# A change to a kernel

A Trainium2 kernel in raw Bass. Each change is traced through the code before it is run; then its result is given, and at the end why.

## The inputs

The reference program's inputs, by name, type and shape:

~~~text
x: float32 [256, 512]
src: int32 [8192]
dst: int32 [8192]
edge_attr_512: float32 [8192, 512]
node_vec1: float32 [256, 1]
L0_gnn_gcn_W: float32 [7, 512, 512]
L0_gnn_gcn_b: float32 [7, 512]
L0_gnn_norm_g: float32 [7, 512]
L0_gnn_norm_b: float32 [7, 512]
L0_gnn_vn_emb: float32 [512]
L0_gnn_vn_W1: float32 [6, 512, 512]
L0_gnn_vn_b1: float32 [6, 512]
L0_gnn_vn_g: float32 [6, 512]
L0_gnn_vn_beta: float32 [6, 512]
L0_gnn_vn_W2: float32 [6, 512, 512]
L0_gnn_vn_b2: float32 [6, 512]
L1_gnn_f_w1: float32 [64, 16]
L1_gnn_f_b1: float32 [16]
L1_gnn_f_w2: float32 [16, 16]
L1_gnn_f_b2: float32 [16]
L1_gnn_s1_w: float32 [4, 16, 512]
L1_gnn_s1_b: float32 [4, 512]
L1_gnn_b1_w: float32 [4, 16, 512]
L1_gnn_b1_b: float32 [4, 512]
L1_gnn_wq: float32 [4, 512, 512]
L1_gnn_bq: float32 [4, 512]
L1_gnn_wk: float32 [4, 512, 512]
L1_gnn_bk: float32 [4, 512]
L1_gnn_wv: float32 [4, 512, 512]
L1_gnn_bv: float32 [4, 512]
L1_gnn_wo: float32 [4, 512, 512]
L1_gnn_bo: float32 [4, 512]
L1_gnn_s2_w: float32 [4, 16, 512]
L1_gnn_s2_b: float32 [4, 512]
L1_gnn_b2_w: float32 [4, 16, 512]
L1_gnn_b2_b: float32 [4, 512]
L1_gnn_m_w1: float32 [4, 512, 512]
L1_gnn_m_b1: float32 [4, 512]
L1_gnn_m_w2: float32 [4, 512, 512]
L1_gnn_m_b2: float32 [4, 512]
L2_gnn_wc: float32 [512, 512]
L2_gnn_wn: float32 [512, 512]
L2_gnn_bias: float32 [512]
L3_gnn_path_coeffs: float32 [64]
L3_gnn_path_indices: int32 [64, 3]
~~~

## The kernel

This version passes the check below. Parts that the changes do not touch are left out, as marked.

~~~python
from contextlib import ExitStack
import concourse.bass as bass
import concourse.mybir as mybir
import numpy as np
F32 = mybir.dt.float32
BF16 = mybir.dt.bfloat16
I32 = mybir.dt.int32
ALU = mybir.AluOpType
ACT = mybir.ActivationFunctionType
AX = mybir.AxisListType
P = 128
N = 256
NT = N // P
D = 512
CT = D // P
# ... lines 16 to 19 left out
HEADS = 4
DH = D // HEADS
NF = 32
NC = 16
SEGS, EXT, PATHS = 16, 32, 64
SIZES = [10, 14, 14, 14, 12]
GROUPS = len(SIZES)
TG = max(SIZES)
# ... lines 28 to 43 stand in the diff
BY_ACT = 3
# ... lines 45 to 50 stand in the diff
DEN_SCALE = float(2.0 ** 40)
DEN_SHIFT = float(40 * np.log(2.0))
DEN_TINY = float(2.0 ** -60)
TWO_PI = 2 * np.pi
PI_A = 6.28125
PI_B = float(np.floor((TWO_PI - PI_A) * 2 ** 24) / 2 ** 24)
PI_C = float(TWO_PI - PI_A - PI_B)
# ... lines 58 to 61 left out
def column_table():
    at, col = {}, 0
    for name, n in COL_A + COL_B:
        at[name] = col
        col += CT * n
    return at, CT * sum(n for _, n in COL_A), CT * sum(n for _, n in COL_B)
# ... lines 68 to 71 left out
class Steps:
    def __init__(self, eng, sem):
        self.eng, self.sem, self.base, self.n = eng, sem, 0, 0
    def link(self, ins):
        self.mark(ins)
        self.await_marked()
    def mark(self, ins):
        self.n += 1
        ins.then_inc(self.sem, 1)
    def await_marked(self):
        self.eng.wait_ge(self.sem, self.base + self.n)
    def enter(self, it, per):
        self.outer, self.start, self.per = self.base, self.base + self.n, per
        self.base, self.n = it * per + self.start, 0
    def leave(self, times):
        assert self.n == self.per, self.n
        self.base, self.n = self.start, self.per * times
def gnn_stack_kernel(nc, A, out):
    COL, NCOL_A, NCOL_B = column_table()
    ctx = ExitStack()
    with ctx:
        def sb(name, shape, dt=F32):
            return ctx.enter_context(nc.sbuf_tensor(name, shape, dt))
        def sem(name):
            return ctx.enter_context(nc.semaphore(name))
        PS = ctx.enter_context(nc.psum_tensor("PS", [P, 8, 512], F32))
        def chunks(bank):
            return PS[:, bank:bank + 2, :].rearrange("p b (c n) -> p (b c) n", n=N)
        GW = TG * D
        big = sb("big", [P, 5 * GW])
        part = [big[:, i * GW:(i + 1) * GW].rearrange("p (j d) -> p j d", j=TG) for i in range(5)]
# ... lines 103 to 105 left out
        R = big[:, 3 * GW:3 * GW + 10 * 1024]
        spare = big[:, 3 * GW + 10 * 1024:5 * GW]
# ... lines 108 to 113 left out
        x = sb("x", [P, NT, D])
        h = sb("h", [P, NT, D])
        xn = sb("xn", [P, NT, D])
# ... lines 117 to 133 left out
        tail = sb("tail", [P, 8 * D])
        brow = tail[:, 0:4 * D]
        tabw = tail[:, 4 * D:6 * D].rearrange("q (i d) -> q i d", i=2)
        prod = tail[:, 0:RING * TG * EXT].rearrange("p (r j u) -> p r j u", r=RING, u=EXT)
        assert RING * TG * EXT <= 4 * D
        assert RING * TG * EXT + TG * P <= 8 * D
        prods = [tail[:, RING * TG * EXT:RING * TG * EXT + TG * P].rearrange("p (j q) -> p j q", q=P), sb("prods1", [P, TG, P])]
        hotd_xn = xn[:, :, :].rearrange("p t (i n) -> p (t i) n", n=N)
# ... lines 142 to 154 stand in the diff
        dst_f = sb("dst_f", [P, ET])
        dst_n = sb("dst_n", [P, ET])
        iota_f = sb("iota_f", [P, N])
        iota_b = sb("iota_b", [P, N], BF16)
        iota_p = sb("iota_p", [P, NT])
# ... lines 160 to 166 left out
        ident = sb("ident", [P, P])
# ... lines 168 to 173 left out
        zero, ln_tiny, den_shift, one, ln_eps = (consts[:, i:i + 1] for i in range(5))
# ... lines 175 to 212 left out
        path = sb("path", [1, (PATHS + AHEAD) * 4], I32)
        path_raw = sb("path_raw", [1, PATHS * 3], I32)
        coef = sb("coef", [P, PATHS])
        x_in, edges_in, par_in, gb_in = map(sem, ["x_in", "edges_in", "par_in", "gb_in"])
        noise_in, path_in, path_clear = map(sem, ["noise_in", "path_in", "path_clear"])
        w_in = [sem(f"w_in{i}") for i in range(6)]
        tabw_in = [sem(f"tabw_in{i}") for i in range(2)]
        x2_in = [sem(f"x2_in{g}") for g in range(GROUPS)]
        x1_in = [sem(f"x1_in{g}") for g in range(GROUPS)]
        h_kept = sem("h_kept")
        out_done = sem("out_done")
        zeroed, consts_set, edges_f, hot_ready, src_squared, src_hot, hot_used, cnt_set, cntT_done, cntT_set = map(
            sem, ["zeroed", "consts_set", "edges_f", "hot_ready", "src_squared", "src_hot", "hot_used", "cnt_set",
                  "cntT_done", "cntT_set"])
        par_turned, cols_set = map(sem, ["par_turned", "cols_set"])
        angle_set, emb_set, cond_a, cond_z, cond_e, cond_s, cond_b, cond_set = map(
            sem, ["angle_set", "emb_set", "cond_a", "cond_z", "cond_e", "cond_s", "cond_b", "cond_set"])
        st_set, ln_var, ln_est, ln_out, tr_done, yT_done = map(
            sem, ["st_set", "ln_var", "ln_est", "ln_out", "tr_done", "yT_done"])
        bias_added = sem("bias_added")
        dve_step, act_step, pool_step = sem("dve_step"), sem("act_step"), sem("pool_step")
        b1_in, hT_ready, vn_hidden, vn_var, vn_est, vn_act, vn_half, vn_set = map(
            sem, ["b1_in", "hT_ready", "vn_hidden", "vn_var", "vn_est", "vn_act", "vn_half", "vn_set"])
        indeg_done, md_ready, mdT_done, ex_ready, mex_ready, den_done, num_done, rec_est, z_ready, conv_done = map(
            sem, ["indeg_done", "md_ready", "mdT_done", "ex_ready", "mex_ready", "den_done", "num_done",
                  "rec_est", "z_ready", "conv_done"])
        tab_done, tab_ready, y_ready, yT_ready, q_done, k_done, v_done, q_ready, k_ready, v_ready = map(
            sem, ["tab_done", "tab_ready", "y_ready", "yT_ready", "q_done", "k_done", "v_done", "q_ready", "k_ready",
                  "v_ready"])
        sc_done, smax_ready, exp_ready, p_ready, pT_done, pT_act, pT_dve, o_done, o_ready, proj_done = map(
            sem, ["sc_done", "smax_ready", "exp_ready", "p_ready", "pT_done", "pT_act", "pT_dve", "o_done", "o_ready",
                  "proj_done"])
        up_done, up_ready, down_done = map(sem, ["up_done", "up_ready", "down_done"])
# ... lines 246 to 259 stand in the diff
        def rows(ap):
            return ap.rearrange("(c p) n -> p c n", p=P)
        def one_row(ap):
            return ap.rearrange("(a n) -> a n", a=1)
        def nodes(ap):
            return ap.rearrange("(t p) d -> p t d", p=P)
        @block.sync
        def _(sp):
            def load_w(i, weight, bias):
                sp.dma_start(wbuf[i], rows(weight)).then_inc(w_in[i], 16)
                if bias is not None:
                    sp.dma_start(bias_of(i), spread(one_row(bias))).then_inc(w_in[i], 16)
            def spread(row):
                return row.to_broadcast([P, D])
            def load_tab(i, b):
                ws, bs, wb, bb = [("s1_w", "s1_b", "b1_w", "b1_b"), ("s2_w", "s2_b", "b2_w", "b2_b")][i]
                for g in range(4):
                    weight, bias = ((ws, bs), (wb, bb))[g // 2]
                    sp.dma_start(tabw[32 * g:32 * g + NC, i, :], A["L1_gnn_" + weight][b, :, :]).then_inc(tabw_in[i], 16)
                    sp.dma_start(tabw[32 * g + NC:32 * g + NC + 1, i, :],
                                 A["L1_gnn_" + bias][bass.ds(b, 1), :]).then_inc(tabw_in[i], 16)
            sp.dma_start(src_i[:], A["src"].rearrange("(p t) -> p t", t=ET)).then_inc(edges_in, 16)
            sp.dma_start(dst_i[:], A["dst"].rearrange("(p t) -> p t", t=ET)).then_inc(edges_in, 16)
            sp.dma_start(emb, A["node_vec1"].rearrange("n a -> a n").to_broadcast([2 * NF, N])).then_inc(noise_in, 16)
            sp.dma_start(fw1[:], A["L1_gnn_f_w1"]).then_inc(noise_in, 16)
            sp.dma_start(fw2[:], A["L1_gnn_f_w2"]).then_inc(noise_in, 16)
            sp.dma_start(fb[:, 0:1], A["L1_gnn_f_b1"].rearrange("(n a) -> n a", a=1)).then_inc(noise_in, 16)
            sp.dma_start(fb[:, 1:2], A["L1_gnn_f_b2"].rearrange("(n a) -> n a", a=1)).then_inc(noise_in, 16)
            sp.dma_start(x[:], nodes(A["x"])).then_inc(x_in, 16)
            for tile, names in ((par_a, COL_A), (par_b, COL_B)):
                r = 0
                for name, n in names:
                    full = ("L1_gnn_" if name in ("bq", "bk", "m_b1") else "L0_gnn_") + name
                    a = A[full]
# ... lines 294 to 296 left out
            sp.dma_start(path_raw[:], A["L3_gnn_path_indices"].rearrange("(a k) c -> a (k c)", a=1)).then_inc(path_in, 16)
            sp.dma_start(coef[:], one_row(A["L3_gnn_path_coeffs"]).to_broadcast([P, PATHS])).then_inc(path_in, 16)
            load_w(0, A["L0_gnn_gcn_W"][0], A["L0_gnn_gcn_b"][0])
            load_w(1, A["L0_gnn_vn_W1"][0], None)
            load_w(2, A["L0_gnn_vn_W2"][0], None)
            sp.dma_start(b1_rows, A["L0_gnn_vn_b1"].rearrange("(a l) d -> a (l d)", a=1)).then_inc(b1_in, 16)
            for k, name in enumerate(("norm_g", "norm_b")):
                sp.dma_start(gb[:, k, :], A["L0_gnn_" + name][LAYERS - 1:LAYERS, :].to_broadcast([P, D])).then_inc(gb_in, 16)
            load_w(5, A["L1_gnn_wv"][0], A["L1_gnn_bv"][0])
            load_w(3, A["L1_gnn_wq"][0], None)
            load_w(4, A["L1_gnn_wk"][0], None)
            load_tab(0, 0)
            load_tab(1, 0)
            def edge_group(g):
# ... lines 311 to 318 stand in the diff
                sp.dma_start(wbuf[0], rows(A["L0_gnn_gcn_W"][bass.ds(l, 1)].rearrange("a k n -> (a k) n"))).then_inc(w_in[0], 16)
                sp.dma_start(bias_of(0), spread(A["L0_gnn_gcn_b"][bass.ds(l, 1), :])).then_inc(w_in[0], 16)
            with sp.Fori(1, LAYERS - 1) as l:
                conv_weights(l)
                sp.wait_ge(vn_hidden, l)
                sp.dma_start(wbuf[1], rows(A["L0_gnn_vn_W1"][bass.ds(l, 1)].rearrange("a k n -> (a k) n"))).then_inc(w_in[1], 16)
                sp.wait_ge(vn_half, l * 2)
                sp.dma_start(wbuf[2], rows(A["L0_gnn_vn_W2"][bass.ds(l, 1)].rearrange("a k n -> (a k) n"))).then_inc(w_in[2], 16)
            conv_weights(LAYERS - 1)
            sp.wait_ge(vn_hidden, LAYERS - 1)
            load_w(1, A["L1_gnn_m_w1"][0], None)
            sp.wait_ge(vn_half, (LAYERS - 1) * 2)
            load_w(2, A["L1_gnn_m_w2"][0], A["L1_gnn_m_b2"][0])
            sp.wait_ge(conv_done, 2 * LAYERS)
            sp.wait_ge(bias_added, LAYERS)
            load_w(0, A["L1_gnn_wo"][0], A["L1_gnn_bo"][0])
            def w_at(name, b):
                return rows(A["L1_gnn_" + name][bass.ds(b, 1)].rearrange("a k n -> (a k) n"))
            with sp.Fori(0, BLOCKS - 1) as b:
# ... lines 338 to 346 left out
                sp.dma_start(bias_of(5), spread(A["L1_gnn_bv"][bass.ds(b + 1, 1), :])).then_inc(w_in[5], 16)
# ... lines 348 to 352 left out
                sp.dma_start(bias_of(0), spread(A["L1_gnn_bo"][bass.ds(b + 1, 1), :])).then_inc(w_in[0], 16)
# ... lines 354 to 358 left out
                sp.dma_start(bias_of(2), spread(A["L1_gnn_m_b2"][bass.ds(b + 1, 1), :])).then_inc(w_in[2], 16)
            sp.wait_ge(q_done, 2 * BLOCKS)
            load_w(3, A["L2_gnn_wn"], None)
            sp.wait_ge(v_done, 2 * BLOCKS)
            sp.wait_ge(v_ready, 2 * BLOCKS)
            load_w(5, A["L2_gnn_wc"], A["L2_gnn_bias"])
            for t in range(NT):
                sp.wait_ge(h_ready, t + 1)
                sp.dma_start(nodes(h_rows)[:, t, :], h[:, t, :]).then_inc(h_kept, 16)
# ... lines 368 to 374 stand in the diff
            sp.wait_ge(final, 2)
            sp.dma_start(nodes(out)[:, 1, :], x[:, 1, :]).then_inc(out_done, 16)
            sp.wait_ge(out_done, 32)
        @block.gpsimd
        def _(pool):
            pool.memset(ident[:], 0.0).then_inc(zeroed, 1)
            pool.memset(ones[:], 1.0).then_inc(consts_set, 1)
            pool.memset(consts[:, 0:1], 0.0).then_inc(consts_set, 1)
            pool.memset(consts[:, 1:2], DEN_TINY).then_inc(consts_set, 1)
            pool.memset(consts[:, 2:3], DEN_SHIFT).then_inc(consts_set, 1)
            pool.memset(one, 1.0).then_inc(consts_set, 1)
            pool.memset(minus_half[:], -0.5).then_inc(consts_set, 1)
            pool.memset(ln_eps, LN_EPS).then_inc(consts_set, 1)
            pool.memset(condT[:], 1.0).then_inc(consts_set, 1)
            pool.iota(iota_f[:], pattern=[[1, N]], base=0, channel_multiplier=0,
                      allow_small_or_imprecise_dtypes=True).then_inc(consts_set, 1)
            pool.iota(iota_b[:], pattern=[[1, N]], base=0, channel_multiplier=0,
# ... lines 392 to 406 stand in the diff
                pool.memset(freq[half, 2:3], float(np.pi / 2) * k).then_inc(consts_set, 1)
            pool.wait_ge(zeroed, 1)
            pool.wait_ge(consts_set, CONSTS - 1)
            pool.affine_select(out=ident[:], in_=ident[:], compare_op=ALU.not_equal, fill=1.0, base=0,
                               pattern=[[-1, P]], channel_multiplier=1).then_inc(consts_set, 1)
            steps = Steps(pool, pool_step)
            link = steps.link
            pool.wait_ge(consts_set, CONSTS)
            pool.wait_ge(noise_in, 16 * 5)
            link(pool.tensor_scalar(freq[:, 0:1], freq_i[:], float(np.float32(TWO_PI / 16)), None, ALU.mult))
            link(pool.tensor_scalar(emb, emb, freq[:, 0:1], None, ALU.mult))
            link(pool.tensor_scalar(turns, emb, float(1 / TWO_PI), freq[:, 1:2], ALU.mult, ALU.add))
            link(pool.tensor_scalar(turns, turns, ROUND, None, ALU.add))
            link(pool.tensor_scalar(turns, turns, -ROUND, None, ALU.add))
            for third in (PI_A, PI_B, PI_C):
                link(pool.tensor_scalar(turn_part, turns, third, None, ALU.mult))
                link(pool.tensor_tensor(emb, emb, turn_part, ALU.subtract))
            link(pool.tensor_scalar(turns, emb, freq[:, 2:3], PI_CLIP, ALU.add, ALU.min))
# ... lines 425 to 439 left out
            def zero_sums(g):
                pool.memset(part[SUM_AT[g]][:, ZERO_CUT[1]:SIZES[g], :], 0.0).then_inc(acc_zero, 1)
            def fetch_sources(g):
                for j in range(SIZES[g]):
                    tile = START[g] + j
                    pool.indirect_dma_start(out=part[SOURCE_AT[g]][:, j, :], out_offset=None, in_=h_rows,
                                            in_offset=bass.IndirectOffsetOnAxis(ap=src_i[:, tile:tile + 1], axis=0)
# ... lines 447 to 449 left out
            zero_sums(0)
            inverse_root(LN_L3)
            pool.wait_ge(edges_in, 32)
            pool.wait_ge(h_kept, 16 * NT)
# ... lines 454 to 460 stand in the diff
                    fetch_sources(g + 1)
        @block.scalar
        def _(act):
            steps = Steps(act, act_step)
            def turned(tr):
# ... lines 466 to 468 left out
            def hot_turn(i, first):
                for k in range(HOT - BY_ACT, HOT):
                    if not first:
                        act.wait_ge(hot_used, i * HOT + (k + 1 - HOT))
                    act.activation(hot_s[:, k, :], iota_f[:], ACT.Square,
                                   bias=src_n[:, bass.ds(i * HOT + k, 1)]).then_inc(src_squared, 1)
                for k in range(HOT - BY_ACT, HOT):
                    n = k + 1 - (HOT - BY_ACT)
                    act.wait_ge(src_squared, i * BY_ACT + n)
                    act.activation(hot_s[:, k, :], hot_s[:, k, :], ACT.Relu, bias=one, scale=-1.0).then_inc(src_hot, 1)
            act.preload_act_table_set("natural_log_exp_and_others")
            act.wait_ge(consts_set, CONSTS)
# ... lines 481 to 485 left out
            act.activation(emb, turns, ACT.Sin, bias=zero[0:2 * NF, :]).then_inc(emb_set, 1)
            act.preload_act_table_set("natural_log_exp_and_others")
            act.wait_ge(cond_z, 1)
            act.activation(ce, cz, ACT.Exp, bias=zero[0:NC, :], scale=-1.0).then_inc(cond_e, 1)
            def layer0(l, first):
                for b in turned(l):
                    for c in (2 * b, 2 * b + 1):
                        if first:
                            act.activation(hT[:, c, :], chunks(0)[:, c, :], ACT.Relu, bias=zero).then_inc(hT_ready, 1)
                        else:
                            act.activation(hT[:, c, :], chunks(0)[:, c, :], ACT.Relu,
                                           bias=cols[:, bass.ds(l * CT + (COL["norm_b"] - CT + c), 1)],
                                           scale=cols[:, bass.ds(l * CT + (COL["norm_g"] - CT + c), 1)],
                                           accum_out=hsum[:, c:c + 1]).then_inc(hT_ready, 1)
                for b in range(2):
                    act.wait_ge(mdT_done, l * 2 + (b + 1))
                    act.activation(ex[:, :, b * N:(b + 1) * N], halves(6 + b), ACT.Exp, bias=zero).then_inc(ex_ready, 1)
                for b in range(2):
                    act.wait_ge(den_done, l * 2 + (b + 1))
                    steps.link(act.activation(rec[:, 2 * b:2 * b + 2, :], chunks(0)[:, 2 * b:2 * b + 2, :], ACT.Ln,
                                              bias=ln_tiny, scale=DEN_SCALE))
                    act.activation(rec[:, 2 * b:2 * b + 2, :], rec[:, 2 * b:2 * b + 2, :], ACT.Exp, bias=den_shift,
                                   scale=-1.0).then_inc(rec_est, 1)
# ... lines 509 to 511 left out
            for g in range(4):
                act.activation(condT[32 * g:32 * g + NC, :], PS[0:NC, 7, 0:N], ACT.Identity, bias=fb[:, 1:2]).then_inc(cond_set, 1)
# ... lines 514 to 517 left out
            def table(k, t):
                for part in range(2):
                    act.wait_ge(tab_done, k * 4 + (2 * t + part + 1))
                    act.activation(tab[:, part, t, :], PS[:, 4 + 2 * part + t, :], ACT.Identity,
                                   bias=zero if part else one).then_inc(tab_ready, 1)
            def y_turned(k, bank):
                for t in range(NT):
                    act.wait_ge(yT_done, k * 2 + (t + 1))
                    for i in range(1 + t):
                        some = slice(2 * i, 2 * i + 2) if t else slice(0, CT)
# ... lines 528 to 530 left out
            def block1(b, last):
                y_turned(b * 2, 2)
                for hd in range(HEADS):
                    act.wait_ge(q_done, b * 2 + (hd // 2 + 1))
                    act.activation(qT[:, hd, :], chunks(0)[:, hd, :], ACT.Identity,
                                   bias=cols[:, bass.ds(b * CT + (COL["bq"] + hd), 1)]).then_inc(q_ready, 1)
                for t in range(NT):
                    act.wait_ge(smax_ready, b * 2 + (t + 1))
                    for hd in range(HEADS):
                        k = t * HEADS + hd
                        act.activation(prob[:, t, hd, :], prob[:, t, hd, :], ACT.Exp,
                                       bias=nmax[:, k:k + 1]).then_inc(exp_ready, 1)
                for i in range(2):
                    act.wait_ge(pT_done, b * 4 + (2 * i + 1))
                    act.activation(probT[:, 0, 2 * i:2 * i + 2, :], chunks(4)[:, 2 * i:2 * i + 2, :],
                                   ACT.Copy).then_inc(pT_act, 1)
                for i in range(2):
                    act.wait_ge(o_done, b * 2 + (i + 1))
                    act.activation(oT[:, 2 * i:2 * i + 2, :], chunks(0)[:, 2 * i:2 * i + 2, :], ACT.Copy).then_inc(o_ready, 1)
# ... lines 550 to 552 left out
                for c in range(CT):
                    act.wait_ge(up_done, b * 2 + (c // 2 + 1))
                    act.activation(mT[:, c, :], chunks(2)[:, c, :], ACT.Relu,
                                   bias=cols[:, bass.ds(b * CT + (COL["m_b1"] + c), 1)]).then_inc(up_ready, 1)
                if not last:
# ... lines 558 to 564 left out
            for t in range(NT):
                act.wait_ge(tr_done, TR_L2 * 2 + (t + 1))
                act.activation(hT[:, :, t * P:(t + 1) * P], turned_tile(t), ACT.Relu, bias=zero).then_inc(yT_ready, 1)
            for t in range(NT):
                act.wait_ge(beta_done, t + 1)
                act.activation(v[:, t, :], PS[:, 2 + t, :], ACT.Copy).then_inc(beta_ready, 1)
            def hot(g, j):
                tile = START[g] + j
                act.activation(hotd(j), iota_f[:], ACT.Square, bias=dst_n[:, tile:tile + 1]).then_inc(hot_squared, 1)
                act.wait_ge(hot_squared, tile + 1)
                act.activation(hotd(j), hotd(j), ACT.Relu, bias=one, scale=-1.0).then_inc(hotd_ready, 1)
# ... lines 576 to 605 stand in the diff
                return pe.matmul(o, lhsT, rhs, start=start, stop=stop)
            with pe.Fori(0, ET // HOT) as i:
                for k in range(HOT):
                    pe.wait_ge(hot_ready, i * (2 * HOT - BY_ACT) + (k + 1 + min(k + 1, HOT - BY_ACT)))
                    if k >= HOT - BY_ACT:
                        pe.wait_ge(src_hot, i * BY_ACT + (k + 1 - (HOT - BY_ACT)))
                    for s in range(NT):
                        ins = pe.matmul(PS[:, 2 + s, 0:N], hot_s[:, k, s * P:(s + 1) * P], hot_d[:, k, :],
                                        start=False, stop=True, skip_group_check=True)
                    ins.then_inc(hot_used, 1)
            pe.wait_ge(consts_set, CONSTS)
            pe.wait_ge(par_in, 16 * (len(COL_A) + len(COL_B)))
            pe.transpose(PS[:, 0, 0:NCOL_A], par_a, ident[0:NCOL_A, 0:NCOL_A]).then_inc(par_turned, 1)
            pe.transpose(PS[:, 1, 0:NCOL_B], par_b, ident[0:NCOL_B, 0:NCOL_B]).then_inc(par_turned, 1)
# ... lines 620 to 626 left out
            def turn(tr, ready, value):
                for t in range(NT):
                    pe.wait_ge(ready, value + (t + 1))
                    for c in range(CT):
                        ins = pe.transpose(chunks(0)[:, c, t * P:(t + 1) * P], xn[:, t, c * P:(c + 1) * P], ident[:])
                        if t == NT - 1 and c % 2:
                            ins.then_inc(tr_done, 1)
            def dense(bank, inT, i, done, ready, value):
                for t in range(NT):
                    for c in range(CT):
                        if t == 0 and c % 2 == 0 and ready is not None:
# ... lines 638 to 786 left out
            def turn_tile(t):
                pe.wait_ge(ln_out, OUT_L2 * 2 + (t + 1))
                for c in range(CT):
                    ins = pe.transpose(turned_tile(t)[:, c, :], xn[:, t, c * P:(c + 1) * P], ident[:])
# ... lines 791 to 807 left out
                for t in range(NT):
                    ins = mm(PS[:, 6 + s, :], cntT[:, t, s * P:(s + 1) * P], v[:, t, :], t == 0, t == NT - 1)
                ins.then_inc(gamma_done, 1)
            def add_tile(g, j):
                for t in range(NT):
# ... lines 813 to 846 stand in the diff
            link = steps.link
            carried = []
            def carry():
                carried.append(0)
                dve.memset(idle[0:1, len(carried):len(carried) + 1], 0.0)
            def stats(t, inp):
                return dve.bn_stats(st[:, t, :], inp[:, t, :])
            def aggregate(n, t):
# ... lines 855 to 857 left out
                dve.tensor_scalar(var[:, t:t + 1], mv[:, t, 1:2], LN_EPS, None, ALU.add).then_inc(ln_var, 1)
# ... lines 859 to 866 left out
            def normalise(n, t, inp):
                dve.wait_ge(ln_est, n * 2 + (t + 1))
                dve.tensor_scalar(xn[:, t, :], inp[:, t, :], mv[:, t, 0:1], rstd[:, t:t + 1],
                                  ALU.subtract, ALU.mult).then_inc(ln_out, 1)
            def residual(t, bank, done, value, to):
                dve.wait_ge(done, value + (t + 1))
                link(dve.tensor_tensor(to[:, t, :], PS[:, bank + t, :], to[:, t, :], ALU.add))
                stats(t, to).then_inc(st_set, 1)
            def add_bias(i, to):
                for t in range(NT):
                    ins = dve.tensor_tensor(to[:, t, :], to[:, t, :], bias_of(i), ALU.add)
                ins.then_inc(bias_added, 1)
            dve.memset(path[:], 0).then_inc(path_clear, 1)
# ... lines 880 to 882 left out
            dve.tensor_scalar(dst_n[:], dst_i[:], -1.0, None, ALU.mult).then_inc(edges_f, 1)
            dve.tensor_scalar(src_n[:], src_i[:], -1.0, None, ALU.mult).then_inc(edges_f, 1)
            dve.memset(PS[:, 2:4, :], 0.0).then_inc(edges_f, 1)
            dve.wait_ge(edges_f, 5)
            dve.wait_ge(consts_set, CONSTS)
            def hot(tile, k):
                if k < HOT - BY_ACT:
                    dve.tensor_scalar(hot_s[:, k, :], iota_b[:], src_f[:, bass.ds(tile, 1)], None, ALU.is_equal).then_inc(hot_ready, 1)
                dve.tensor_scalar(hot_d[:, k, :], iota_b[:], dst_f[:, bass.ds(tile, 1)], None, ALU.is_equal).then_inc(hot_ready, 1)
# ... lines 892 to 905 left out
            dve.tensor_copy(cols[:, NCOL_A:], PS[:, 1, 0:NCOL_B]).then_inc(cols_set, 1)
            dve.wait_ge(cols_set, 2)
            dve.wait_ge(path_in, 32)
            dve.wait_ge(path_clear, 1)
            table = path[0:1, :].rearrange("a (r k) -> a r k", k=4)
# ... lines 911 to 928 stand in the diff
                    ins = dve.tensor_tensor_reduce(out=scrap[:, c, :], in0=PS[:, bank, k * P:(k + 1) * P], in1=ident[:],
                                                   scale=1.0, scalar=0.0, op0=ALU.mult, op1=ALU.add, accum_out=into[:, c:c + 1])
                return ins
            dve.wait_ge(cond_a, 1)
            dve.tensor_scalar(cz, PS[0:NC, 6, 0:N], fb[:, 0:1], None, ALU.add).then_inc(cond_z, 1)
            def layer0(l, first):
                layer_norm(l, x if first else h)
                dve.wait_ge(hT_ready, l * CT + CT)
                def par(name, at=0, n=CT):
                    return cols[:, bass.ds(l * CT + (COL[name] - CT + at), n)]
# ... lines 939 to 942 left out
                else:
                    link(dve.tensor_tensor(hmax_b[:], hmax[:], par("vn_b2"), ALU.add))
# ... lines 945 to 948 left out
                    dve.tensor_scalar(vvar[:, 0:1], vmv[:, 1:2], LN_EPS, None, ALU.add).then_inc(vn_var, 1)
                    link(own_columns(VN_HIDDEN, vcen, 0, CT))
                    link(dve.scalar_tensor_tensor(out=vcen[:], in0=vcen[:], scalar=vmv[:, 0:1], in1=par("vn_g"),
                                                  op0=ALU.subtract, op1=ALU.mult))
                    dve.wait_ge(vn_est, l)
                    link(dve.scalar_tensor_tensor(out=vhid[:], in0=vcen[:], scalar=vvar[:, 1:2], in1=par("vn_beta"),
                                                  op0=ALU.mult, op1=ALU.add))
                    dve.tensor_scalar(vhid[:], vhid[:], 0.0, None, ALU.max).then_inc(vn_act, 1)
                for b in range(2):
                    two = slice(2 * b, 2 * b + 2)
                    if first:
                        link(dve.tensor_tensor(vmax[:, two], hmax[:, two], vn[:, two], ALU.add))
                    else:
                        dve.wait_ge(vn_half, l * 2 + (b - 1))
                        link(own_columns(VN_OUT + b, vraw, 2 * b, 2))
                        dve.tensor_tensor(vn[:, two], vraw[:, two], par("vn_b2", 2 * b, 2), ALU.add).then_inc(vn_set, 1)
# ... lines 965 to 973 left out
                def message(b):
                    half = slice(b * N, (b + 1) * N)
                    dve.wait_ge(mdT_done, l * 2 + (b + 1))
                    dve.wait_ge(ex_ready, l * 2 + (b + 1))
                    dve.tensor_tensor(mex[:, :, half], halves(6 + b), ex[:, :, half], ALU.mult).then_inc(mex_ready, 1)
# ... lines 979 to 999 left out
                if first:
# ... lines 1001 to 1011 left out
                    dve.tensor_tensor(cz, cz, ce, ALU.mult).then_inc(cond_s, 1)
# ... lines 1013 to 1043 left out
            for t in range(NT):
                dve.wait_ge(st_set, LN_L1_IN * 2 + (t + 1))
                link(dve.bn_aggr(mv[:, t, :], st[:, t, :]))
                dve.tensor_scalar(var_in[:, t:t + 1], mv[:, t, 1:2], LN_EPS, None, ALU.add).then_inc(ln_var, 1)
                link(dve.tensor_scalar(h[:, t, :], x[:, t, :], mv[:, t, 0:1], 0.0, ALU.subtract, ALU.max))
                stats(t, h).then_inc(st_set, 1)
            def first_var(t):
                dve.wait_ge(st_set, LN_BLOCK * 2 + (t + 1))
                link(dve.bn_aggr(mv[:, t, :], st[:, t, :]))
                dve.scalar_tensor_tensor(out=var[:, t:t + 1], in0=var_in[:, t:t + 1], scalar=ln_eps,
                                         in1=mv[:, t, 1:2], op0=ALU.mult, op1=ALU.add).then_inc(ln_var, 1)
            def cond_norm(k, t, variance=None):
# ... lines 1056 to 1064 left out
                dve.scalar_tensor_tensor(out=xn[:, t, :], in0=xn[:, t, :], scalar=rstd[:, t:t + 1],
                                         in1=tab[:, 1, t, :], op0=ALU.mult, op1=ALU.add).then_inc(y_ready, 1)
            def block1(b, last):
# ... lines 1068 to 1070 left out
                for hd in range(HEADS):
                    dve.wait_ge(k_done, b * 2 + (hd // 2 + 1))
                    dve.tensor_scalar(kT[:, hd, :], chunks(4)[:, hd, :], cols[:, bass.ds(b * CT + (COL["bk"] + hd), 1)],
                                      None, ALU.add).then_inc(k_ready, 1)
                for t in range(NT):
# ... lines 1076 to 1084 left out
                    four = slice(t * HEADS, (t + 1) * HEADS)
                    dve.tensor_scalar(nmax[:, four], smax[:, four], -1.0, None, ALU.mult).then_inc(smax_ready, 1)
                for t in range(NT):
                    four = slice(t * HEADS, (t + 1) * HEADS)
                    for hd in range(HEADS):
                        k = t * HEADS + hd
                        dve.wait_ge(exp_ready, b * 8 + (k + 1))
                        ins = dve.tensor_tensor_reduce(out=prob[:, t, hd, :], in0=prob[:, t, hd, :],
                                                       in1=cnt[:, t, :], scale=1.0, scalar=0.0,
                                                       op0=ALU.mult, op1=ALU.add, accum_out=den[:, k:k + 1])
                    link(ins)
                    link(dve.tensor_scalar(den[:, four], den[:, four], TINY, None, ALU.max))
                    link(dve.reciprocal(rden[:, four], den[:, four]))
                    for hd in range(HEADS):
                        k = t * HEADS + hd
                        dve.tensor_scalar(prob[:, t, hd, :], prob[:, t, hd, :], rden[:, k:k + 1], None,
                                          ALU.mult).then_inc(p_ready, 1)
# ... lines 1102 to 1104 left out
                    dve.tensor_tensor(v[:, t, :], PS[:, t, :], bias_of(5), ALU.add).then_inc(v_ready, 1)
# ... lines 1106 to 1110 left out
                    residual(t, 2, proj_done, b * 2, h)
                    cond_norm(b * 2 + 1, t)
                dve.wait_ge(w_in[2], b * 32 + ((LAYERS - 1) * 16 + 32))
                carry()
                add_bias(2, h)
# ... lines 1116 to 1122 stand in the diff
                for t in range(NT):
                    residual(t, 0, down_done, b * 2, x if last else h)
                    if last:
                        aggregate(LN_L2, t)
                        normalise(LN_L2, t, x)
# ... lines 1128 to 1131 left out
            for t in range(NT):
                dve.wait_ge(ln_est, LN_L1_IN * 2 + (t + 1))
                ins = dve.tensor_scalar(h[:, t, :], h[:, t, :], rstd_in[:, t:t + 1], None, ALU.mult)
# ... lines 1135 to 1144 left out
            for t in range(NT):
                dve.wait_ge(alpha_done, t + 1)
                ins = dve.tensor_tensor(x[:, t, :], PS[:, 4 + t, :], x[:, t, :], ALU.add)
            link(ins)
            for t in range(NT):
                dve.wait_ge(gamma_done, t + 1)
                link(dve.scalar_tensor_tensor(out=x[:, t, :], in0=PS[:, 6 + t, :], scalar=outrec[:, t:t + 1],
                                              in1=x[:, t, :], op0=ALU.mult, op1=ALU.add))
                stats(t, x).then_inc(st_set, 1)
            for t in range(NT):
                aggregate(LN_L3, t)
                link(dve.tensor_scalar(xn[:, t, :], x[:, t, :], mv[:, t, 0:1], 0.0, ALU.subtract, ALU.max))
            for t in range(NT):
# ... lines 1158 to 1204 stand in the diff
_OUTS = [((N, D), "float32")]
def kernel(**inputs):
    import numpy as _np
    import concourse.bacc as _bacc
    from concourse import mybir as _mybir
# ... lines 1210 to 1221 left out
~~~

## The check

Each version is built for the chip and then run in the instruction-level simulator with its race detector on. The run must end, and the outputs must be finite and agree with the reference within bounds. A version can fail by a data race, a semaphore race, a deadlock, NaN or inf, wrong values, a read of memory that it has not written, or a refusal by the build. The simulator fills memory that was never written with NaN and refuses most reads of bytes that still belong to an earlier tile.

## Change 1, to the kernel above

~~~diff
--- before.py
+++ after.py
@@ -28,16 +28,20 @@
 START = [sum(SIZES[:g]) for g in range(GROUPS + 1)]
 assert START[GROUPS] == ET
 RING = 4
-SETS = 5
-SUMMED = PATHS - 4 * SETS
-SUMMED_FIRST = 16
-SUMMED_PER_SET = (SUMMED - SUMMED_FIRST) // (SETS - 1)
-assert SUMMED_FIRST + SUMMED_PER_SET * (SETS - 1) == SUMMED
-STEPS = 2 * SUMMED
+SETS = 8
+SETS_OF = [8, 6, 5, 5, 5]
+FIRST_SET_ROW = PATHS - 4 * SETS
+SUMMED_OF = [PATHS - 4 * n for n in SETS_OF]
+CUTS = [[4, 8, 12, 16, 20, 24, 28, 32], [8, 16, 20, 24, 28, 40], [16, 23, 30, 37, 44], [16, 23, 30, 37, 44],
+        [14, 22, 25, 28, 28]]
+assert all(len(c) == n for c, n in zip(CUTS, SETS_OF))
+SPLIT_ROWS, SPLIT_TILE = SUMMED_OF[-1] - CUTS[-1][-1], SIZES[-1] // 2
+SET_AT = [sum(SETS_OF[:g]) for g in range(GROUPS + 1)]
+STEP_AT = [2 * sum(SUMMED_OF[:g]) for g in range(GROUPS)] + [2 * sum(SUMMED_OF) + 2 * SPLIT_ROWS]
 EDGE_AT = [0, 3, 0, 3, 0]
 SOURCE_AT = [1, 4, 2, 1, 4]
 SUM_AT = [2, 1, 4, 2, 1]
-SPREAD_AT = 3
+SUMS_AT = 3
 ZERO_CUT = (2, 8)
 HOT = 8
 FILL, FILL_L1_IN = 6, (11, 6, 1)
@@ -45,6 +49,7 @@
 LN_EPS = 1e-5
 MSG_EPS = 1e-7
 AHEAD = 2
+OUT_ORDER = [0, 2, 3, 1, 4, 5, 6, 7]
 CONSTS = 18
 MASKED = -1e30
 TINY = 1e-30
@@ -142,13 +147,8 @@
         hotd_more = sb("hotd_more", [P, TG - 4, N])
         def hotd(j):
             return hotd_xn[:, j, :] if j < 4 else hotd_more[:, j - 4, :]
-        rows_all = spare[:, N:N + 3 * PATHS].bitcast(I32)
-        lane = sb("lane", [P, 1])
-        negcol = sb("negcol", [P, 2, SETS])
         setcoef = sb("setcoef", [P, SETS])
-        place = part[SPREAD_AT].rearrange("p j d -> p (j d)")
-        spread_rows = place[:, 0:SETS * D].rearrange("p (s h n) -> p s h n", s=SETS, n=N)
-        set_sums = place[:, SETS * D:SETS * D + SETS * N].rearrange("p (s n) -> p s n", s=SETS)
+        set_sums = part[SUMS_AT].rearrange("p j d -> p (j d)")[:, 0:SETS * N].rearrange("p (s n) -> p s n", s=SETS)
         dst_i = region(2)[:, 0:ET].bitcast(I32)
         src_i = sb("src_i", [P, ET], I32)
         src_f, src_n = (region(2)[:, i * ET:(i + 1) * ET] for i in (2, 3))
@@ -246,14 +246,16 @@
         beta_done, beta_ready, alpha_done, gamma_done = map(sem, ["beta_done", "beta_ready", "alpha_done", "gamma_done"])
         h_ready, hot_squared, hotd_ready, acc_zero, path_step, tile_summed, final = map(
             sem, ["h_ready", "hot_squared", "hotd_ready", "acc_zero", "path_step", "tile_summed", "final"])
-        segment_in, lanes_set, negcol_set, set_ready, set_used, place_squared, place_ready, sums_out = map(
-            sem, ["segment_in", "lanes_set", "negcol_set", "set_ready", "set_used", "place_squared", "place_ready", "sums_out"])
+        set_ready, set_used, setcoef_set, sums_out, sums_turned = map(
+            sem, ["set_ready", "set_used", "setcoef_set", "sums_out", "sums_turned"])
         h_rows = nc.dram_tensor("h_rows", (N, D), F32, kind="Internal").ap()
         block = ctx.enter_context(nc.Block())
         def halves(bank):
             return PS[:, bank, :].rearrange("p (t d) -> p t d", t=NT)
         def turned_tile(bank):
             return PS[:, bank, :].rearrange("p (c n) -> p c n", c=CT)
+        def set_bank(k):
+            return PS[:, k, 0:N] if k >= 2 else PS[:, k + 2, N:2 * N]
         def bias_of(i):
             k = min(i, 3)
             return brow[:, k * D:(k + 1) * D]
@@ -311,8 +313,6 @@
                 rows_of = A["edge_attr_512"].rearrange("(p t) d -> p t d", t=ET)
                 sp.dma_start(part[EDGE_AT[g]][:, 0:SIZES[g], :], rows_of[:, START[g]:START[g + 1], :]).then_inc(x2_in[g], 16)
             edge_group(0)
-            sp.dma_start(rows_all, A["L3_gnn_path_indices"].rearrange("(a k) c -> a (k c)", a=1).to_broadcast([P, 3 * PATHS])
-                         ).then_inc(segment_in, 16)
             def conv_weights(l):
                 sp.wait_ge(conv_done, l * 2)
                 sp.wait_ge(bias_added, l)
@@ -368,7 +368,7 @@
             sp.wait_ge(x1_in[0], 16 * SIZES[0])
             edge_group(1)
             for g in range(2, GROUPS):
-                sp.wait_ge(path_step, (g - 1) * STEPS)
+                sp.wait_ge(path_step, STEP_AT[g - 1])
                 edge_group(g)
             sp.wait_ge(final, 1)
             sp.dma_start(nodes(out)[:, 0, :], x[:, 0, :]).then_inc(out_done, 16)
@@ -392,15 +392,8 @@
                       allow_small_or_imprecise_dtypes=True).then_inc(consts_set, 1)
             pool.iota(iota_p[:], pattern=[[P, NT]], base=0, channel_multiplier=1,
                       allow_small_or_imprecise_dtypes=True).then_inc(consts_set, 1)
-            for q in range(4):
-                pool.wait_ge(consts_set, 10)
-                if q:
-                    pool.wait_ge(lanes_set, q)
-                pool.iota(lane[EXT * q:EXT * (q + 1), :], pattern=[[0, 1]], base=0, channel_multiplier=-1,
-                          allow_small_or_imprecise_dtypes=True).then_inc(lanes_set, 1)
             for k in range(2):
                 half = slice(NF * k, NF * (k + 1))
-                pool.wait_ge(lanes_set, 4)
                 pool.wait_ge(consts_set, 11 + 3 * k)
                 pool.iota(freq_i[half, :], pattern=[[0, 1]], base=1, channel_multiplier=1).then_inc(consts_set, 1)
                 pool.memset(freq[half, 1:2], 0.25 * k).then_inc(consts_set, 1)
@@ -454,7 +447,7 @@
             fetch_sources(0)
             fetch_sources(1)
             for g in range(1, GROUPS):
-                pool.wait_ge(path_step, g * STEPS)
+                pool.wait_ge(path_step, STEP_AT[g])
                 zero_sums(g)
                 if g + 1 < GROUPS:
                     pool.wait_ge(tile_summed, START[g])
@@ -576,30 +569,20 @@
             def zero_sums(g):
                 cut = part[SUM_AT[g]][:, ZERO_CUT[0]:ZERO_CUT[1], :].rearrange("p j d -> p (j d)")
                 act.activation(cut, zero.to_broadcast([P, (ZERO_CUT[1] - ZERO_CUT[0]) * D]), ACT.Copy).then_inc(acc_zero, 1)
-            def place_rows():
-                for s in range(SETS):
-                    for half in range(2):
-                        at = spread_rows[:, s, half, :]
-                        act.activation(at, iota_f[:], ACT.Square, bias=negcol[:, half, s:s + 1]).then_inc(place_squared, 1)
-                        act.wait_ge(place_squared, 2 * s + half + 1)
-                        act.activation(at, at, ACT.Relu, bias=one, scale=-1.0).then_inc(place_ready, 1)
             act.wait_ge(h_ready, NT)
             zero_sums(0)
             for j in range(SIZES[0]):
                 hot(0, j)
             for g in range(1, GROUPS):
-                act.wait_ge(path_step, g * STEPS)
+                act.wait_ge(path_step, STEP_AT[g])
                 zero_sums(g)
-                if g == GROUPS - 1:
-                    act.wait_ge(negcol_set, 1)
-                    place_rows()
                 for j in range(SIZES[g]):
                     act.wait_ge(tile_summed, min(START[g - 1] + j + 1, START[g]))
                     hot(g, j)
-            for s in range(SETS):
-                act.wait_ge(set_used, (GROUPS - 1) * SETS + s + 1)
-                act.activation(set_sums[:, s, :], PS[:, 2 + s, 0:N], ACT.Copy,
-                               scale=setcoef[:, s:s + 1]).then_inc(sums_out, 1)
+            act.wait_ge(setcoef_set, 1)
+            for k in OUT_ORDER:
+                act.wait_ge(set_used, SET_AT[GROUPS - 1] + max(0, k - (SETS - SETS_OF[-1]) + 1))
+                act.activation(set_sums[:, k, :], set_bank(k), ACT.Copy, scale=setcoef[:, k:k + 1]).then_inc(sums_out, 1)
         @block.tensor
         def _(pe):
             def mm(o, lhsT, rhs, start, stop):
@@ -813,34 +796,36 @@
                     ins = pe.matmul(PS[:, t, :], hotd(j)[:, t * P:(t + 1) * P], part[SUM_AT[g]][:, j, :],
                                     start=False, stop=True, skip_group_check=True)
                 ins.then_inc(tile_summed, 1)
-            def sum_group(g):
-                pe.wait_ge(path_step, (g + 1) * STEPS)
-                for j in range(SIZES[g]):
+            def sum_tiles(g, lo, hi, step):
+                pe.wait_ge(path_step, step)
+                for j in range(lo, hi):
                     add_tile(g, j)
-            def sum_set(g, s):
-                n = g * SETS + s
+            def sum_set(g, i):
+                n = SET_AT[g] + i
                 pe.wait_ge(set_ready, n + 1)
                 for j in range(SIZES[g]):
                     pe.wait_ge(hotd_ready, START[g] + j + 1)
-                    ins = pe.matmul(PS[:, 2 + s, 0:N], prods[n % 2][:, j, :], hotd(j),
+                    ins = pe.matmul(set_bank(SETS - SETS_OF[g] + i), prods[n % 2][:, j, :], hotd(j),
                                     start=False, stop=True, skip_group_check=True)
                 ins.then_inc(set_used, 1)
-            def spread_set(s):
-                pe.wait_ge(place_ready, 2 * SETS)
-                pe.wait_ge(sums_out, s + 1)
-                for t in range(NT):
-                    pe.matmul(PS[:, t, :], set_sums[:, s, t * P:(t + 1) * P],
-                              spread_rows[:, s, :, :].rearrange("p h n -> p (h n)"),
-                              start=False, stop=True, skip_group_check=True)
+            def turn_sums(lo, hi):
+                for n in range(lo, hi):
+                    pe.wait_ge(sums_out, hi)
+                    k = OUT_ORDER[n]
+                    for t in range(NT):
+                        ins = pe.transpose(set_bank(k)[:, t * P:(t + 1) * P], set_sums[:, k, t * P:(t + 1) * P], ident[:])
+                    ins.then_inc(sums_turned, 1)
             for g in range(GROUPS):
                 if g:
-                    sum_group(g - 1)
-                for s in range(SETS):
-                    sum_set(g, s)
-                    if g == GROUPS - 1 and s:
-                        spread_set(s - 1)
-            spread_set(SETS - 1)
-            sum_group(GROUPS - 1)
+                    sum_tiles(g - 1, 0, SIZES[g - 1], STEP_AT[g])
+                for i in range(SETS_OF[g]):
+                    sum_set(g, i)
+                    if g == GROUPS - 1 and i:
+                        turn_sums((0, 2, 4, 5)[i - 1], (2, 4, 5, 6)[i - 1])
+            turn_sums(6, 7)
+            sum_tiles(GROUPS - 1, 0, SPLIT_TILE, STEP_AT[GROUPS - 1] + 2 * SUMMED_OF[-1])
+            turn_sums(7, 8)
+            sum_tiles(GROUPS - 1, SPLIT_TILE, SIZES[-1], STEP_AT[GROUPS])
         @block.vector
         def _(dve):
             steps = Steps(dve, dve_step)
@@ -911,18 +896,12 @@
             raw = path_raw[0:1, :].rearrange("a (r k) -> a r k", k=3)
             dve.tensor_scalar(table[:, 0:PATHS, 0:2], raw[:, :, 0:2], EXT, None, ALU.mult)
             link(dve.tensor_scalar(table[:, AHEAD:, 2:3], raw[:, :, 2:3], EXT, None, ALU.mult))
-            def set_places():
-                dve.wait_ge(lanes_set, 4)
-                dve.wait_ge(segment_in, 16)
-                segment_of = rows_all.rearrange("p (s q c) -> p s q c", q=4, c=3)[:, SUMMED // 4:, :, 2]
-                coef_of = coef[:, SUMMED:].rearrange("p (s q) -> p s q", q=4)
+            def set_coefs():
+                coef_of = coef[:, FIRST_SET_ROW:].rearrange("p (s q) -> p s q", q=4)
                 for q in range(4):
                     quarter = slice(EXT * q, EXT * (q + 1))
-                    dve.tensor_scalar(negcol[quarter, 0, :], segment_of[quarter, :, q], -float(EXT), lane[quarter, 0:1],
-                                      ALU.mult, ALU.add)
                     ins = dve.tensor_copy(setcoef[quarter, :], coef_of[quarter, :, q])
-                link(ins)
-                dve.tensor_scalar(negcol[:, 1, :], negcol[:, 0, :], float(N), None, ALU.add).then_inc(negcol_set, 1)
+                ins.then_inc(setcoef_set, 1)
             def own_columns(bank, into, first, n):
                 for k in range(n):
                     c = first + k
@@ -1116,7 +1095,7 @@
                 dve.wait_ge(bias_added, b * 2 + (LAYERS + 2))
                 if last:
                     link(dve.tensor_tensor(x[:], x[:], h[:], ALU.add))
-                    set_places()
+                    set_coefs()
                     for t in range(NT):
                         dve.wait_ge(cntT_done, 1)
                         dve.tensor_copy(cntT[:, t, :], PS[:, 4 + t, 0:N]).then_inc(cntT_set, 1)
@@ -1158,47 +1137,74 @@
                 dve.wait_ge(ln_est, LN_L3 * 2 + (t + 1))
                 dve.tensor_scalar(h[:, t, :], xn[:, t, :], rstd[:, t:t + 1], None, ALU.mult).then_inc(h_ready, 1)
             dve.memset(PS[:, 0:NT, :], 0.0)
-            dve.memset(PS[:, 2:2 + SETS, 0:N], 0.0)
+            dve.memset(PS[:, 2:8, 0:N], 0.0)
+            dve.memset(PS[:, 2:4, N:2 * N], 0.0)
             regs = [[dve.alloc_register(f"path{u}_{k}") for k in range(4)] for u in range(RING)]
+            def load_rows(row, n_rows):
+                dve.load([r for four in regs[0:n_rows] for r in four], path[0:1, row * 4:(row + n_rows) * 4])
+                return [[dve.snap(r, min_val=0, max_val=(SEGS - 1) * EXT) for r in four[0:3]] for four in regs[0:n_rows]]
             for g in range(GROUPS):
                 dve.wait_ge(x2_in[g], 16)
                 dve.wait_ge(x1_in[g], 16 * SIZES[g])
                 n = SIZES[g]
                 xs, xe, sums = (part[at[g]][:, 0:n, :] for at in (SOURCE_AT, EDGE_AT, SUM_AT))
-                def load_rows(row, n_rows):
-                    dve.load([r for four in regs[0:n_rows] for r in four], path[0:1, row * 4:(row + n_rows) * 4])
-                    return [[dve.snap(r, min_val=0, max_val=(SEGS - 1) * EXT) for r in four[0:3]] for four in regs[0:n_rows]]
-                def add_product(row, i3):
-                    o = sums[:, :, bass.ds(i3, EXT)]
-                    dve.tensor_tensor(o, o, prod[:, row % RING, 0:n, :], ALU.add)._wait_ge(
-                        path_step, g * STEPS + 2 * row + 1).then_inc(path_step, 1)
-                def summed_rows(lo, hi):
+                step = [STEP_AT[g]]
+                product_at, added_at = {}, {}
+                def product(row, tiles, i1, i2):
+                    dve.scalar_tensor_tensor(
+                        out=prod[:, row % RING, tiles, :], in0=xs[:, tiles, bass.ds(i1, EXT)], scalar=coef[:, row:row + 1],
+                        in1=xe[:, tiles, bass.ds(i2, EXT)], op0=ALU.mult, op1=ALU.mult).then_inc(path_step, 1)
+                    step[0] += 1
+                    product_at[row] = step[0]
+                def add_product(row, tiles, i3):
+                    o = sums[:, tiles, bass.ds(i3, EXT)]
+                    dve.tensor_tensor(o, o, prod[:, row % RING, tiles, :], ALU.add)._wait_ge(
+                        path_step, max(product_at[row], added_at.get(row - 1, 0))).then_inc(path_step, 1)
+                    step[0] += 1
+                    added_at[row] = step[0]
+                def summed_rows(lo, hi, tiles=slice(0, n), tiles_at_first=None):
                     for first in range(lo, hi, 4):
                         rows_at = load_rows(first, min(4, hi - first))
                         for row, (i1, i2, i3) in enumerate(rows_at, first):
                             if row >= AHEAD:
-                                add_product(row - AHEAD, i3)
-                            if row < SUMMED:
-                                dve.scalar_tensor_tensor(
-                                    out=prod[:, row % RING, 0:n, :], in0=xs[:, :, bass.ds(i1, EXT)],
-                                    scalar=coef[:, row:row + 1], in1=xe[:, :, bass.ds(i2, EXT)],
-                                    op0=ALU.mult, op1=ALU.mult).then_inc(path_step, 1)
-                def set_rows(s):
-                    if g * SETS + s >= 2:
-                        dve.wait_ge(set_used, g * SETS + s - 1)
-                    for q, (i1, i2, _) in enumerate(load_rows(SUMMED + 4 * s, 4)):
-                        ins = dve.tensor_tensor(prods[(g * SETS + s) % 2][:, 0:n, q * EXT:(q + 1) * EXT],
+                                if row - AHEAD >= lo or tiles_at_first is None:
+                                    add_product(row - AHEAD, tiles, i3)
+                                elif tiles_at_first:
+                                    add_product(row - AHEAD, tiles_at_first, i3)
+                            if row < SUMMED_OF[g]:
+                                product(row, tiles, i1, i2)
+                def set_rows(i):
+                    at = SET_AT[g] + i
+                    if at >= 2:
+                        dve.wait_ge(set_used, at - 1)
+                    row = FIRST_SET_ROW + 4 * (SETS - SETS_OF[g] + i)
+                    for q, (i1, i2, _) in enumerate(load_rows(row, 4)):
+                        ins = dve.tensor_tensor(prods[at % 2][:, 0:n, q * EXT:(q + 1) * EXT],
                                                 xs[:, :, bass.ds(i1, EXT)], xe[:, :, bass.ds(i2, EXT)], ALU.mult)
                     ins.then_inc(set_ready, 1)
                 set_rows(0)
                 dve.memset(part[SUM_AT[g]][:, 0:ZERO_CUT[0], :], 0.0).then_inc(acc_zero, 1)
                 summed_rows(0, AHEAD)
                 dve.wait_ge(acc_zero, (g + 1) * 3)
-                summed_rows(AHEAD, SUMMED_FIRST)
-                for s in range(1, SETS):
-                    set_rows(s)
-                    summed_rows(SUMMED_FIRST + SUMMED_PER_SET * (s - 1), SUMMED_FIRST + SUMMED_PER_SET * s)
-                summed_rows(SUMMED, SUMMED + AHEAD)
+                summed_rows(AHEAD, CUTS[g][0])
+                for i in range(1, SETS_OF[g]):
+                    set_rows(i)
+                    summed_rows(CUTS[g][i - 1], CUTS[g][i])
+                last = CUTS[g][-1]
+                if last == SUMMED_OF[g]:
+                    summed_rows(last, last + AHEAD)
+                else:
+                    every, some = slice(0, n), slice(0, SPLIT_TILE)
+                    summed_rows(last, SUMMED_OF[g] + AHEAD, some, every)
+                    added_at.clear()
+                    summed_rows(last, SUMMED_OF[g] + AHEAD, slice(SPLIT_TILE, n), False)
+                assert step[0] == STEP_AT[g + 1]
+            for at, k in enumerate(OUT_ORDER):
+                dve.wait_ge(sums_turned, max(at + 1, (2, 2, 4, 4)[at] if at < 4 else 0))
+                turned = set_bank(k).rearrange("p (t c) -> p t c", t=NT)
+                for q, (_, _, i3) in enumerate(load_rows(FIRST_SET_ROW + 4 * k + AHEAD, 4)):
+                    o = x[:, :, bass.ds(i3, EXT)]
+                    link(dve.tensor_tensor(o, o, turned[:, :, q * EXT:(q + 1) * EXT], ALU.add))
             for t in range(NT):
                 dve.wait_ge(tile_summed, ET)
                 dve.tensor_tensor(x[:, t, :], PS[:, t, :], x[:, t, :], ALU.add).then_inc(final, 1)
~~~

### Trace

1. The diff, in order.
   - Constants: SETS 8, SETS_OF, CUTS, SET_AT, STEP_AT and OUT_ORDER replace the uniform counts.
   - Buffers: `lane`, `negcol`, `rows_all` and the spread rows go. `setcoef` becomes 8 wide, and `set_sums` is the first 2048 columns of part[3].
   - Semaphores: `setcoef_set` and `sums_turned` are new; the lane, segment and place ones go. `set_bank` is new.
   - SP, Pool: path_step thresholds change; lane iotas and their waits go.
   - ACT: `place_rows` goes; the set copies follow OUT_ORDER.
   - PE: variable sets, transposes instead of spread matmuls, the last tile sum split in two.
   - DVE: `set_coefs`, wider PSUM memsets, rewritten row loops, a final add into x.

2. Constants by hand. SUMMED_OF = [32, 40, 44, 44, 44], SET_AT = [0, 8, 14, 19, 24, 29]. SPLIT_ROWS = 44-28 = 16 and SPLIT_TILE = 6. STEP_AT = [0, 64, 144, 232, 320, 440]. CUTS have lengths 8, 6, 5, 5, 5 and end at 32, 40, 44, 44, 28.

3. Pool constants without the lane waits. Eight memsets and three iotas give consts_set 11. The half loop waits 11 and then 14, ends at 17, and the select makes 18. Both waits equal every increment issued so far, so they are exact.

4. Does each group reach its STEP_AT? Groups 0 to 3 issue one product and one add per summed row: 64, 80, 88, 88. In group 4, rows 0 to 27 give 28 products and 26 adds. The first split pass adds rows 26 and 27 over every tile, then 16 products and 16 adds on tiles 0:6, giving 320+28+28+32 = 408. The second pass skips rows 26 and 27 because `tiles_at_first` is False, and adds 32 more: 440. The assertion holds, and PE's `STEP_AT[GROUPS - 1] + 2 * SUMMED_OF[-1]` = 408 matches the first pass.

5. Are the adds still ordered? Normally product r is step 2r and add r is 2r+3, so add r waits for max(2r, 2r+1), which is add r-1. In the second pass product 28 is step 409, and after `added_at.clear()` add 28 waits for 409, which covers everything before it. Add 29 then waits for add 28. Both halves of RAW and WAW in `sums` are covered.

6. Is the ring of four `prod` slots safe? Product r follows add r-2, which waited for add r-3, so add r-4 has finished. In the split, product 28 on tiles 6:12 reuses bytes last read by add 24; products 30 and 31 reuse those of adds 26 and 27, over long before 408. At a group boundary product 3 needs the old group's last add, and add 0 of the new group waits for its product 0, which counts past it. The slots hold.

7. Row indices. The table stores i3 shifted by AHEAD, so row 28 gives i3 of row 26, as `add_product(row - AHEAD, ...)` needs. The final loop loads `FIRST_SET_ROW + 4 * k + AHEAD`; k=7 gives rows 62:66 of a 66-row table, hence i3 of rows 60 to 63. Set row in group 1, i=0: 32+4*2 = 40, equal to SUMMED_OF[1]. In group 2: 44. Every row is counted once per group. The unused i1, i2 of rows 64 and 65 are zero from the memset.

8. `prods` reuse. `at` = SET_AT[g]+i, slot at%2, wait set_used at-1. At at=2 it waits for 1, at at=28 for 27: the set two earlier is finished. PE uses the same n%2.

9. PSUM placement. Sets 0 and 1 take the upper halves of banks 2 and 3, sets 2 to 7 the lower halves of banks 2 to 7. The memsets cover exactly these. Banks 6 and 7 last held gamma, which DVE itself read; banks 2 and 3 held beta, which ACT copied before PE made gamma, and DVE waited on gamma_done. All set matmuls have start=False over zeroed data, so by the Trainium skill's PSUM page the value of the bits does not matter.

10. Could a transpose clear accumulate bits of a neighbour in banks 2 or 3? The same page says that a transposed or first matmul acts on the bank's bits, so timing matters. `turn_sums(0, 2)` comes after sum_set(4,1) and waits for sums_out 2, meaning sets 0 and 2 are copied out. Group 4 writes only sets 3 to 7, so bank 2 has no open sum. `turn_sums(2, 4)` waits for 4, meaning sets 3 and 1 are out, and set 3 ended at set_used 25. Data of one half survives the other's transpose, since only bits are cleared.

11. Could two engines meet in one bank? ACT takes k=0 and k=2 after set_used 24, when PE writes banks 0 and 1 or banks 3 and up. It takes k=3 after 25, then k=1 in the same queue, so PE's bank 3 write is over. k=4 waits 26, k=7 waits 29. DVE reads k=0 only at sums_turned 2 and k=3 only at 4, when both halves are transposed. Later k=4 needs 5, and so on, while PE is in another bank or in banks 0 and 1. No collision is left.

12. `set_sums` in part[3]. Group 3's edge rows lie there. ACT has passed path_step 320 and set_used 24, so DVE has finished both uses. Group 4 uses parts 0, 4 and 1. SP's edge_group(4) goes to part 0 after 232. Removed waits had covered the removed spread rows; the one on `negcol_set` had also covered `setcoef`, for which ACT now waits on `setcoef_set`.

13. Deadlock on PE? turn_sums(0,2) needs ACT past all hots of group 4; those wait at most for tile_summed START[4], incremented before sum_set(4,0). turn_sums(4,5) follows i=3 and needs 26; turn_sums(5,6) follows i=4 and needs 27; k=6 needs 28 and k=7 needs 29, all issued before. DVE's set_rows(4) waits for 27, which PE raises before any transpose depending on a later set. PE waits for 408 after DVE's sets are issued. No cycle appears.

14. Split reading: PE reads part[1] tiles 0:6 while DVE writes tiles 6:12, disjoint columns. tile_summed still reaches 64 for the last add.

15. Values. prods columns are (q, u), so the bank has partitions (q, u) and nodes as columns. `setcoef` scales by quarter from coef 32+4s+q. The transpose gives nodes on partitions and (t, q u) columns, matching `turned[:, :, q * EXT:(q + 1) * EXT]` added to x[:, t, i3]. One PSUM input, fp32, legal. Repeated i3 are serialised by `link`.

16. `set_coefs`: four copies to 32-aligned quarters, the increment on the last; VectorE is strict FIFO, and coef was awaited by path_in 32. ACT waits setcoef_set. The dropped `link(ins)` lies in the `last` branch, outside the counted loop trips.

17. Forecast: no fault found. The riskiest new access is the transpose into a bank shared by two sets; `pe.wait_ge(sums_out, hi)` together with DVE's (2, 2, 4, 4) thresholds closes it. The rest of the doubt lies in how the builder treats the new register loads.

Verdict before the run: it passes the check (chance of passing: 88 in 100).

### Result

The version passed the check. It also gave the right result on a Trainium2 chip.

## Why change 1 passed

A near version failed with a data race:

~~~text
PsumBankConflict: PSUM bank conflict (core 0): DVE READ(PS) and the earlier PE WRITE(PS) both use PSUM bank 3, partitions 0-31, and nothing orders them: the earlier instruction is PE instruction #1572 and engine DVE is only synchronized with PE instructions through #1570.
Prior Instruction I-2796 :  PE Matmult out=[dt.float32@PS_set+1920:[[4096, 128], [1, 128]]] in=[dt.float32@ident_set:[[128, 128], [1, 128]], dt.float32@big_set+21888:[[35840, 128], [1, 128]]] start_tensor_calc=True stop_tensor_calc=True is_transpose=True tile_size=(128, 128) tile_position=(0, 0)  update:S[sums_turned]++1
[cut]
~~~

From that version to this one:

~~~diff
--- before.py
+++ after.py
@@ -1201,5 +1201,5 @@
                 assert step[0] == STEP_AT[g + 1]
             for at, k in enumerate(OUT_ORDER):
-                dve.wait_ge(sums_turned, at + 1)
+                dve.wait_ge(sums_turned, max(at + 1, (2, 2, 4, 4)[at] if at < 4 else 0))
                 turned = set_bank(k).rearrange("p (t c) -> p t c", t=NT)
                 for q, (_, _, i3) in enumerate(load_rows(FIRST_SET_ROW + 4 * k + AHEAD, 4)):
~~~

The easiest place to break it is the final add into `x`. `set_bank` puts two sets in one bank: sets 0 and 2 share bank 2, sets 1 and 3 share bank 3. OUT_ORDER turns sets 0 and 2 as its first two entries and sets 3 and 1 as its next two. PE transposes each pair in one `turn_sums` call, while DVE reads the sets one at a time.

The rule comes from the skill page on PSUM and from the message: two engines may not use one bank and quadrant unordered, even at disjoint columns. The line that keeps it for bank 3 is `dve.wait_ge(sums_turned, max(at + 1, (2, 2, 4, 4)[at] if at < 4 else 0))`. DVE reads set 0 only at 2 and set 3 only at 4, when no transpose into that bank is left.

The near version waited for `at + 1`. At at=2 DVE read set 3 at count 3. The message's write at PS+1920 is bank 3, upper half, second 128 columns. Its input at big+21888 is 21504+256+128, so this is the second transpose of set 1, PE #1572, with DVE synchronised only through #1570. Bank 2 at at=0 had no such gap: `set_rows(4)` of group 4 had already made DVE wait for set_used 27, which PE raises in `sum_set(4, 2)`, after `turn_sums(0, 2)`, and matmuls complete in program order.

Before the transposes, `pe.wait_ge(sums_out, hi)` holds PE until ACT has copied both halves.

The trace in hindsight. Step 11 decided it, with step 10: the threshold 4 for set 3, not `at + 1`, keeps DVE out of bank 3 while PE is still transposing its other half. The threshold 2 for set 0 is true but not needed, since the wait for set_used 27 already orders bank 2. The near run confirms that this is the sensitive place. The recount gives 64, 144, 232, 320, then 408 and 440 for path_step, and 26 to 29 for the set_used waits of sets 4 to 7, as written. Step 9 rested on left-out lines for the order of the beta copies before gamma, and step 16 for where the `last` branch is called. The pass settles step 17's doubt about the register loads for the build, and the chip run gave the right result.

To carry over. When a change packs two results into one PSUM bank, check that each reader on another engine waits for the last write into the whole bank, not just for the half it reads, or that the writes still to come wait for that reader.
